# Re-pipelined schedule for the two-layer adjacency GNN: deeper lead, per-half x transfers, and split rank, bias and output stages

A Trainium2 kernel in raw Bass, reviewed for correctness before it was run.

## The reference

~~~python
import numpy as np
import jax
import jax.numpy as jnp
def _softmax(x, axis=-1):
    return jax.nn.softmax(x, axis=axis)
def _gelu(x):
    return jax.nn.gelu(x, approximate=True)
def _silu(x):
    return jax.nn.silu(x)
def _sigmoid(x):
    return jax.nn.sigmoid(x)
def _layernorm(x, axis=-1, eps=1e-05):
    m = jnp.mean(x, axis=axis, keepdims=True)
    v = jnp.var(x, axis=axis, keepdims=True)
    return (x - m) / jnp.sqrt(v + eps)
def _scatter_add(tgt, idx, src, axis=0):
    return tgt.at[idx].add(src)
def _segment_sum(src, seg, n):
    return jax.ops.segment_sum(src, seg, n)
kernel_name = 'mk_adj_preln_d1_adj_r2_ec2c25'
def setup_inputs(seed: int=0):
    np.random.seed(seed)
    _w = jnp.asarray
    def _rec_inputs():
        import jax
        import jax.numpy as jnp
        _gk = jax.random.key(seed)
        x = 7.22e-05 + 1 * jax.random.normal(jax.random.fold_in(_gk, 1), (32, 256, 1024), jnp.float32)
        _w = (1.0 + jnp.arange(256, dtype=jnp.float32)) ** (-0.5)
        _w = _w / _w.mean()
        _pij = jnp.clip(0.03125 * _w[:, None] * _w[None, :], 0.0, 1.0)
        _a = jax.random.uniform(jax.random.fold_in(_gk, 2), (256, 256)) < _pij
        _a = jnp.logical_or(_a, jnp.swapaxes(_a, -1, -2))
        _a = jnp.logical_or(_a, jnp.eye(256, dtype=bool))
        _af = _a.astype(jnp.float32)
        _af = _af * jax.random.uniform(jax.random.fold_in(_gk, 3), (256, 256), jnp.float32, 0.05, 0.0885215)
        adj = _af
        return (x, adj)
    x, adj = _rec_inputs()
    def _L0_gnn_setup():
        import jax, jax.numpy as jnp
        import numpy as np
        B, S, N = (8, 256, 1024)
        HID = 256
        K = 8
        def _construct_adj(x, k):
            Bn, Sn, Nn = x.shape
            fv = x.mean(axis=1)
            nf = fv / jnp.linalg.norm(fv, axis=1, keepdims=True)
            sim = nf[:, :, None] * nf[:, None, :]
            kk = min(k, Nn - 1)
            _, idx = jax.lax.top_k(sim, kk + 1)
            idx = idx[..., 1:]
            b_ix = jnp.arange(Bn)[:, None, None]
            r_ix = jnp.arange(Nn)[None, :, None]
            adj = jnp.zeros((Bn, Nn, Nn), x.dtype).at[b_ix, r_ix, idx].set(1.0)
            adj = jnp.maximum(adj, jnp.swapaxes(adj, 1, 2))
            d = jnp.arange(Nn)
            adj = adj.at[:, d, d].set(1.0)
            return adj
        def _gc(x, adj, W, b):
            deg = adj.sum(axis=2, keepdims=True)
            deg = jnp.where(deg == 0, jnp.ones_like(deg), deg)
            h = x @ W.T + b
            return jnp.einsum('bij,bjh->bih', adj / deg, h)
        key = jax.random.key(seed)
        k0, k1, k2 = jax.random.split(key, 3)
        x = jax.random.normal(k0, (B, S, N), jnp.float32)
        W1 = jax.random.normal(k1, (HID, S), jnp.float32) * 0.02
        b1 = jnp.zeros((HID,), jnp.float32)
        W2 = jax.random.normal(k2, (S, HID), jnp.float32) * 0.02
        b2 = jnp.zeros((S,), jnp.float32)
        return {'x': x, 'W1': W1, 'b1': b1, 'W2': W2, 'b2': b2}
    _L0_gnn_all = _L0_gnn_setup()
    _L0_gnn_in = {k: v for k, v in _L0_gnn_all.items() if k in ('b1', 'b2')}
    del _L0_gnn_all
    return {'x': x, 'adj': adj, 'L0_gnn_b1': _L0_gnn_in['b1'], 'L0_gnn_b2': _L0_gnn_in['b2']}
def reference(x, adj, L0_gnn_b1, L0_gnn_b2):
    import jax
    import jax.numpy as jnp
    def _L0_gnn_ref(x, W1, b1, W2, b2):
        import jax, jax.numpy as jnp
        import numpy as np
        B, S, N = (8, 256, 1024)
        HID = 256
        K = 8
        def _construct_adj(x, k):
            Bn, Sn, Nn = x.shape
            fv = x.mean(axis=1)
            nf = fv / jnp.linalg.norm(fv, axis=1, keepdims=True)
            sim = nf[:, :, None] * nf[:, None, :]
            kk = min(k, Nn - 1)
            _, idx = jax.lax.top_k(sim, kk + 1)
            idx = idx[..., 1:]
            b_ix = jnp.arange(Bn)[:, None, None]
            r_ix = jnp.arange(Nn)[None, :, None]
            adj = jnp.zeros((Bn, Nn, Nn), x.dtype).at[b_ix, r_ix, idx].set(1.0)
            adj = jnp.maximum(adj, jnp.swapaxes(adj, 1, 2))
            d = jnp.arange(Nn)
            adj = adj.at[:, d, d].set(1.0)
            return adj
        def _gc(x, adj, W, b):
            deg = adj.sum(axis=2, keepdims=True)
            deg = jnp.where(deg == 0, jnp.ones_like(deg), deg)
            h = x @ W.T + b
            return jnp.einsum('bij,bjh->bih', adj / deg, h)
        adj = _construct_adj(x, K)
        xr = jnp.swapaxes(x, 1, 2)
        h = jax.nn.relu(_gc(xr, adj, W1, b1))
        h = _gc(h, adj, W2, b2)
        return jnp.swapaxes(h, 1, 2)
    h = jnp.maximum(_layernorm(x, axis=-1), 0.0)
    x = x + _L0_gnn_ref(h, adj, L0_gnn_b1, adj, L0_gnn_b2)
    return x
_drawn_inputs = setup_inputs
def setup_inputs(seed=0):
    import zlib
    import numpy as np
    out = dict(_drawn_inputs(seed))
    spreads = {'L0_gnn_b1': (0.0, 0.403), 'L0_gnn_b2': (0.0, 0.1)}
    factors = {}
    for name, (base, spread) in spreads.items():
        noise = np.random.default_rng([zlib.crc32(name.encode()), seed]).standard_normal(out[name].shape)
        drawn = base * np.exp(spread * noise) if base else spread * noise
        out[name] = jnp.asarray(drawn.astype(out[name].dtype))
    for name, factor in factors.items():
        out[name] = (out[name] * factor).astype(out[name].dtype)
    return out
~~~

## The kernel before

This version passed the check below.

~~~python
import concourse.bass as bass
from concourse import mybir
from contextlib import ExitStack
def adjacency_gnn_kernel(nc, x, adj, b1, b2, out):
    F32 = mybir.dt.float32
    F16 = mybir.dt.float16
    U32 = mybir.dt.uint32
    I32 = mybir.dt.int32
    ALU = mybir.AluOpType
    ACT = mybir.ActivationFunctionType
    AX = mybir.AxisListType
    B, S, N = x.shape
    P = 128
    KT = S // P
    HALF = 512
    NH = N // HALF
    GB = 4
    NG = B // GB
    SLOTS = 2 * GB
    T = 8
    C = T + 1
    DEG = float(T + 1)
    HS = 1024.0
    EPS = 1e-5
    TINY = 2.0 ** -60
    ctx = ExitStack()
    with ctx:
        def sb(name, shape, dt=F32):
            return ctx.enter_context(nc.sbuf_tensor(name, shape, dt))
        def sem(name):
            return ctx.enter_context(nc.semaphore(name))
        x_sb = sb("x_sb", [P, SLOTS, KT, N])
        h_split = sb("h_split", [P, SLOTS, 2, KT, N], F16)
        h_f32 = sb("h_f32", [P, 2, KT, N])
        g_f32 = sb("g_f32", [P, 2, KT, N])
        g_split = sb("g_split", [P, 2, 2, KT, N], F16)
        adj_sb = sb("adj_sb", [P, KT, S])
        w_part = sb("w_part", [P, 2, KT, S], F16)
        w_t = sb("w_t", [P, 2, KT, S], F16)
        ident = sb("ident", [P, P], F16)
        onehot = sb("onehot", [P, 2 * 32], F16)
        eps_t = sb("eps_t", [P, 1])
        b1_t = sb("b1_t", [P, KT])
        b2_t = sb("b2_t", [P, KT])
        setup = sb("setup", [P, 24, KT])
        sc1 = sb("sc1", [P, KT, 2])
        b1p = sb("b1p", [P, KT, 2])
        sc2 = sb("sc2", [P, KT])
        sc2T = sb("sc2T", [P, KT])
        stats = sb("stats", [P, 2, KT, NH, 6])
        meanvar = sb("meanvar", [P, 2, KT, 2])
        std = sb("std", [P, 2, KT])
        nrm = sb("nrm", [P, 5, KT])
        rstd = sb("rstd", [P, 2, KT])
        nmr = sb("nmr", [P, 2, KT])
        h_sum = sb("h_sum", [P, SLOTS, KT])
        g_sum = sb("g_sum", [P, 2, KT])
        fv = sb("fv", [GB, N])
        fv_rest = sb("fv_rest", [GB, N])
        top8 = sb("top8", [GB, 8])
        next8 = sb("next8", [GB, 8])
        rank_idx = sb("rank_idx", [GB, 2, 20], U32)
        fv_min = sb("fv_min", [GB, NG, NH])
        mv_in = sb("mv_in", [P, KT, GB, 2 * C], F16)
        mv_sum = sb("mv_sum", [P, KT, GB, C])
        hub_sum = sb("hub_sum", [P, KT, GB, 2])
        bq = sb("bq", [P, 2, KT, GB, 2])
        gt = sb("gt", [P, KT, GB, T])
        gt_sum = sb("gt_sum", [P, KT, GB])
        d_sum = sb("d_sum", [P, 2, KT, GB])
        q8 = sb("q8", [P, 2, KT, GB])
        q_split = sb("q_split", [P, KT, 2, GB], F16)
        wq = sb("wq", [P, KT, GB])
        bias2 = sb("bias2", [P, 2, KT, GB])
        u2 = sb("u2", [P, 2, KT])
        u_split = sb("u_split", [P, 2, KT, 1], F16)
        ps1 = [ctx.enter_context(nc.psum_tensor(f"ps1_{m}", [P, NH, HALF], F32)) for m in range(KT)]
        ps2 = [ctx.enter_context(nc.psum_tensor(f"ps2_{u}", [P, HALF], F32)) for u in range(2)]
        ps_cs = ctx.enter_context(nc.psum_tensor("ps_cs", [P, HALF], F32))
        ps_mv = ctx.enter_context(nc.psum_tensor("ps_mv", [P, HALF], F32))
        mv1 = ps_mv[:, 0:KT * GB * 2 * C].rearrange("p (m i l j) -> p m i l j", m=KT, i=GB, l=2)
        mv2 = ps_mv[:, 256:256 + KT * 2 * GB].rearrange("p (m l i) -> p m l i", m=KT, l=2)
        consts = sem("consts")
        in_small = sem("in_small")
        setup_dve = sem("setup_dve")
        setup_pool = sem("setup_pool")
        w_split_ready = sem("w_split_ready")
        w_transposed = sem("w_transposed")
        w_ready = sem("w_ready")
        x_in = [sem(f"x_in{s}") for s in range(SLOTS)]
        x_out = [sem(f"x_out{s}") for s in range(SLOTS)]
        s_chain = sem("dve_chain")
        s_var = sem("var_ready")
        s_std = sem("std_ready")
        s_norm = sem("norm_ready")
        s_h = sem("h_ready")
        s_hhi = sem("h_hi_ready")
        s_hlo = sem("h_lo_ready")
        s_cs = sem("colsum_done")
        s_csread = sem("colsum_read")
        s_hubs = sem("hubs_gathered")
        s_mv1 = sem("matvec1_done")
        s_q = sem("q_ready")
        s_bias1 = sem("bias1_ready")
        s_mv2 = sem("matvec2_done")
        s_bias2 = sem("bias2_ready")
        s_gemm1 = sem("gemm1_done")
        s_g = sem("g_ready")
        s_ghi = sem("g_hi_ready")
        s_glo = sem("g_lo_ready")
        s_hubset = sem("hub_columns_set")
        s_gemm2 = sem("gemm2_done")
        s_xb = sem("x_with_bias2")
        s_o = sem("out_ready")
        UN = KT * NH
        def ge(eng, s, v):
            if not isinstance(v, int) or v > 0:
                eng.wait_ge(s, v)
        class At:
            def __init__(self, r, p, i):
                self.i, self.p = i, p
                self.n = 2 * GB * r + GB * p + i
                self.G = 2 * r + p
                self.r = r
                self.slot = GB * p + i
                self.par = i % 2
        def ahead(r, p, i, d):
            t = GB * p + i + d
            a = At(r + t // SLOTS, t % SLOTS // GB, t % GB)
            return a if not isinstance(a.n, int) or 0 <= a.n < B else None
        def run_groups(eng, steps):
            steps(0, 0)
            with eng.Fori(0, NG // 2 - 2) as r:
                steps(r, 1)
                steps(r + 1, 0)
            for r, p in ((NG // 2 - 2, 1), (NG // 2 - 1, 0), (NG // 2 - 1, 1)):
                steps(r, p)
        def nxt(r, p):
            q = (r, 1) if p == 0 else (r + 1, 0)
            return None if isinstance(r, int) and q[0] == NG // 2 else q
        LEAD = 5
        block = ctx.enter_context(nc.Block())
        @block.sync
        def _(sp):
            def load(slot, n):
                sp.dma_start(x_sb[:, slot], x[bass.ds(n, 1)].rearrange("a (k p) n -> p (a k) n", p=P)
                             ).then_inc(x_in[slot], 16)
            sp.dma_start(adj_sb[:, :, :], adj.rearrange("(m p) s -> p m s", p=P)).then_inc(in_small, 16)
            sp.dma_start(b1_t[:, :], b1.rearrange("(m p) -> p m", p=P),
                         allow_slow_non_contiguous=True).then_inc(in_small, 16)
            sp.dma_start(b2_t[:, :], b2.rearrange("(m p) -> p m", p=P),
                         allow_slow_non_contiguous=True).then_inc(in_small, 16)
            for s in range(SLOTS):
                load(s, s)
            def store(a, reload):
                for m in range(KT):
                    sp.wait_ge(s_o, UN * a.n + NH * (m + 1))
                    dst = out[bass.ds(a.n, 1), m * P:(m + 1) * P, :].rearrange("a p n -> p (a n)")
                    sp.dma_start(dst, x_sb[:, a.slot, m]).then_inc(x_out[a.slot], 16)
                if reload:
                    sp.wait_ge(x_out[a.slot], 16 * KT * (a.r + 1))
                    load(a.slot, a.n + SLOTS)
            def steps(r, p):
                for i in range(GB):
                    a = ahead(r, p, i, -1)
                    if a:
                        store(a, not isinstance(a.n, int) or a.n + SLOTS < B)
            run_groups(sp, steps)
            store(At(NG // 2 - 1, 1, GB - 1), False)
            for s in range(SLOTS):
                sp.wait_ge(x_out[s], 16 * KT * (B // SLOTS))
        @block.gpsimd
        def _(pool):
            pool.memset(ident[:, :], 0.0).then_inc(setup_pool, 1)
            pool.memset(onehot[:, :], 0.0).then_inc(setup_pool, 1)
            pool.memset(eps_t[:, :], EPS).then_inc(consts, 1)
            pool.wait_ge(setup_pool, 2)
            pool.affine_select(out=ident[:, :], in_=ident[:, :], compare_op=ALU.not_equal, fill=1.0,
                               base=0, pattern=[[-1, P]], channel_multiplier=1).then_inc(consts, 1)
            pool.memset(onehot[:, 32:33], 1.0).then_inc(consts, 1)
            def h_low(a):
                for k in range(KT):
                    pool.wait_ge(s_hhi, KT * a.n + k + 1)
                    pool.tensor_tensor(h_split[:, a.slot, 1, k], h_f32[:, a.par, k],
                                       h_split[:, a.slot, 0, k], ALU.subtract).then_inc(s_hlo, 1)
            def g_low(a):
                for m in range(KT):
                    pool.wait_ge(s_ghi, KT * a.n + m + 1)
                    pool.tensor_tensor(g_split[:, a.par, 1, m], g_f32[:, a.par, m],
                                       g_split[:, a.par, 0, m], ALU.subtract).then_inc(s_glo, 1)
            pool.wait_ge(setup_dve, 1)
            pool.partition_all_reduce(setup[:, 11, 0:1], setup[:, 10, 0:1], P, bass.bass_isa.ReduceOp.max
                                      ).then_inc(setup_pool, 1)
            for d in range(LEAD):
                h_low(ahead(0, 0, 0, d))
            def steps(r, p):
                for i in range(GB):
                    if b := ahead(r, p, i, LEAD):
                        h_low(b)
                    g_low(At(r, p, i))
            run_groups(pool, steps)
        @block.scalar
        def _(act):
            act.wait_ge(consts, 3)
            def std_dev(a):
                act.wait_ge(s_var, a.n + 1)
                nc.scalar.activation(std[:, a.par], meanvar[:, a.par, :, 1], ACT.Sqrt, bias=eps_t[:, 0:1]
                                     ).then_inc(s_std, 1)
            def h_tiles(a):
                act.wait_ge(s_norm, a.n + 1)
                for k in range(KT):
                    ge(act, s_hlo, KT * (a.n - 2) + k + 1)
                    nc.scalar.activation(h_f32[:, a.par, k], x_sb[:, a.slot, k], ACT.Relu,
                                         bias=nmr[:, a.par, k:k + 1], scale=rstd[:, a.par, k:k + 1],
                                         accum_out=h_sum[:, a.slot, k:k + 1]).then_inc(s_h, 1)
                for k in range(KT):
                    act.wait_ge(s_h, KT * a.n + k + 1)
                    nc.scalar.activation(h_split[:, a.slot, 0, k], h_f32[:, a.par, k], ACT.Copy
                                         ).then_inc(s_hhi, 1)
            def add_bias2(a):
                act.wait_ge(s_bias2, a.G + 1)
                for m in range(KT):
                    nc.scalar.activation(x_sb[:, a.slot, m], x_sb[:, a.slot, m], ACT.Identity,
                                         bias=bias2[:, a.p, m, a.i:a.i + 1]).then_inc(s_xb, 1)
            def g_tiles(a):
                act.wait_ge(s_bias1, a.G + 1)
                for m in range(KT):
                    act.wait_ge(s_gemm1, KT * a.n + m + 1)
                    ge(act, s_glo, KT * (a.n - 2) + m + 1)
                    if m == 0:
                        ge(act, s_hubset, a.n - 1)
                    nc.scalar.activation(g_f32[:, a.par, m], ps1[m][:, :, :].rearrange("p a n -> p (a n)"),
                                         ACT.Relu, bias=bq[:, a.p, m, a.i, 0:1], scale=sc1[:, m, 0:1],
                                         accum_out=g_sum[:, a.par, m:m + 1]).then_inc(s_g, 1)
                ge(act, s_gemm2, UN * (a.n - 1))
                for m in range(KT):
                    act.wait_ge(s_g, KT * a.n + m + 1)
                    nc.scalar.activation(g_split[:, a.par, 0, m], g_f32[:, a.par, m], ACT.Copy
                                         ).then_inc(s_ghi, 1)
            for d in range(LEAD):
                std_dev(ahead(0, 0, 0, d))
                h_tiles(ahead(0, 0, 0, d))
            std_dev(ahead(0, 0, 0, LEAD))
            def steps(r, p):
                for i in range(GB):
                    if b := ahead(r, p, i, LEAD):
                        h_tiles(b)
                    if b := ahead(r, p, i, -1):
                        add_bias2(b)
                    g_tiles(At(r, p, i))
                    if b := ahead(r, p, i, LEAD + 1):
                        std_dev(b)
            run_groups(act, steps)
            add_bias2(At(NG // 2 - 1, 1, GB - 1))
        @block.vector
        def _(dve):
            ch = [0]
            V = nc.vector
            def link(ins):
                ins.then_inc(s_chain, 1)
                ch[0] += 1
                dve.wait_ge(s_chain, ch[0])
            dve.wait_ge(in_small, 48)
            ROWMAX, ROWSUM, CPOW, CINV, BND, BPOW, PINV, PSC, ALPHA, PB = range(10)
            st = lambda j: setup[:, j, :]
            link(V.tensor_reduce(st(ROWMAX), adj_sb[:, :, :], AX.X, ALU.max, apply_absolute_value=True))
            link(V.tensor_reduce(st(ROWSUM), adj_sb[:, :, :], AX.X, ALU.add, apply_absolute_value=True))
            link(V.tensor_scalar(st(ROWMAX), st(ROWMAX), TINY, None, ALU.max))
            link(V.tensor_scalar(st(CPOW).bitcast(I32), st(ROWMAX).bitcast(I32), 0x7F800000, None,
                                 ALU.bitwise_and))
            link(V.reciprocal(st(CINV), st(CPOW)))
            link(V.tensor_scalar(st(CINV), st(CINV), 2.0 ** 13, None, ALU.mult))
            for m in range(KT):
                link(V.tensor_scalar(adj_sb[:, m], adj_sb[:, m], setup[:, CINV, m:m + 1], None, ALU.mult))
            link(V.tensor_copy(w_part[:, 0], adj_sb[:, :, :]))
            link(V.tensor_tensor(w_part[:, 1], adj_sb[:, :, :], w_part[:, 0], ALU.subtract))
            V.tensor_scalar(st(BND), b1_t[:, :], 0.0, None, ALU.add).then_inc(w_split_ready, 1)
            dve.wait_ge(w_split_ready, 1)
            link(V.tensor_reduce(setup[:, BND, :].rearrange("p (m o) -> p m o", o=1),
                                 b1_t[:, :].rearrange("p (m o) -> p m o", o=1), AX.X, ALU.max,
                                 apply_absolute_value=True))
            link(V.scalar_tensor_tensor(st(BND), st(ROWSUM), 32.0, st(BND), ALU.mult, ALU.add))
            link(V.tensor_reduce(setup[:, 10, 0:1], st(BND), AX.X, ALU.max))
            link(V.tensor_scalar(setup[:, 10, 0:1], setup[:, 10, 0:1], TINY, None, ALU.max))
            V.tensor_copy(setup[:, 12, 0:1], setup[:, 10, 0:1]).then_inc(setup_dve, 1)
            dve.wait_ge(setup_pool, 3)
            link(V.tensor_scalar(setup[:, BPOW, 0:1].bitcast(I32), setup[:, 11, 0:1].bitcast(I32),
                                 0x7F800000, None, ALU.bitwise_and))
            link(V.reciprocal(setup[:, PSC, 0:1], setup[:, BPOW, 0:1]))
            link(V.tensor_scalar(setup[:, PSC, 0:1], setup[:, PSC, 0:1], 2.0 ** 11, None, ALU.mult))
            link(V.tensor_scalar(setup[:, PINV, 0:1], setup[:, BPOW, 0:1], 2.0 ** -11, None, ALU.mult))
            psc, pinv = setup[:, PSC, 0:1], setup[:, PINV, 0:1]
            link(V.tensor_scalar(sc1[:, :, 1], st(CPOW), 2.0 ** -13 / HS, psc, ALU.mult, ALU.mult))
            link(V.tensor_scalar(sc1[:, :, 0], sc1[:, :, 1], 1.0 / DEG, None, ALU.mult))
            link(V.tensor_scalar(sc2[:, :], st(CPOW), 2.0 ** -13 / DEG, pinv, ALU.mult, ALU.mult))
            link(V.tensor_scalar(sc2T[:, :], sc2[:, :], float(T), None, ALU.mult))
            for c in range(2):
                link(V.tensor_scalar(b1p[:, :, c], b1_t[:, :], psc, None, ALU.mult))
            dve.wait_ge(w_transposed, 1)
            for w in range(2):
                for m in range(KT):
                    ins = V.tensor_copy(w_t[:, w, :, m * P:(m + 1) * P],
                                        ps1[m][:, w].bitcast(F16)[:, 0:KT * P].rearrange("p (k o) -> p k o", k=KT))
            ins.then_inc(w_ready, 1)
            def bn(a, c):
                dve.wait_ge(x_in[a.slot], 16 * (a.r + 1))
                for k in range(KT):
                    for hf in range(NH):
                        ins = V.bn_stats(stats[:, a.par, k, hf], x_sb[:, a.slot, k, hf * HALF:(hf + 1) * HALF])
                c.link(ins)
                for k in range(KT):
                    ins = V.bn_aggr(meanvar[:, a.par, k], stats[:, a.par, k].rearrange("p h s -> p (h s)"))
                ins.then_inc(s_var, 1)
            def norm(a, c):
                mean, var = meanvar[:, a.par, :, 0], meanvar[:, a.par, :, 1]
                y0, ve, ysq, t1, t2 = (nrm[:, z] for z in range(5))
                dve.wait_ge(s_std, a.n + 1)
                V.reciprocal(y0, std[:, a.par])
                c.link(V.tensor_scalar(ve, var, EPS, None, ALU.add))
                c.link(V.tensor_tensor(ysq, y0, y0, ALU.mult))
                c.link(V.tensor_tensor(t1, ysq, ve, ALU.mult))
                c.link(V.tensor_scalar(t2, t1, -0.5, 1.5, ALU.mult, ALU.add))
                c.link(V.scalar_tensor_tensor(rstd[:, a.par], y0, HS, t2, ALU.mult, ALU.mult))
                V.scalar_tensor_tensor(nmr[:, a.par], mean, -1.0, rstd[:, a.par], ALU.mult, ALU.mult
                                       ).then_inc(s_norm, 1)
            def rank(r, p, c):
                G = 2 * r + p
                dve.wait_ge(s_cs, GB * (G + 1))
                for hf in range(NH):
                    ins = V.tensor_scalar(fv[:, hf * HALF:(hf + 1) * HALF], ps_cs[32 * hf:32 * hf + GB, :],
                                          0.0, None, ALU.add)
                ins.then_inc(s_csread, 1)
                dve.wait_ge(consts, 3)
                dve.wait_ge(s_csread, G + 1)
                idx = rank_idx[:, p]
                c.link(V.max(top8[:, :], fv[:, :]))
                V.max_index(idx[:, 3:11], top8[:, :], fv[:, :])
                c.link(V.match_replace(fv_rest[:, :], top8[:, :], fv[:, :], -1.0))
                c.link(V.max(next8[:, :], fv_rest[:, :]))
                c.link(V.max_index(idx[:, 11:19], next8[:, :], fv_rest[:, :]))
            regs = [dve.alloc_register(f"hub{t}") for t in range(T)]
            def hubs(a):
                dve.load(regs, rank_idx[a.i:a.i + 1, a.p, 4:4 + T])
                return [dve.snap(g, min_val=0, max_val=N - 1) for g in regs]
            def gather(r, p, c):
                G = 2 * r + p
                for i in range(GB):
                    a = At(r, p, i)
                    if i == 0:
                        dve.wait_ge(s_hlo, KT * (a.n + GB))
                        ge(dve, s_mv1, G)
                    V.tensor_scalar(mv_in[:, :, i, T], h_sum[:, a.slot], 1.0 / N, None, ALU.mult)
                    for t, v in enumerate(hubs(a)):
                        ins = V.tensor_copy(mv_in[:, :, i, :].rearrange("p k (l j) -> p l k j", l=2)[:, :, :, t:t + 1],
                                            h_split[:, a.slot, :, :, bass.ds(v, 1)])
                    if i == GB - 1:
                        c.link(ins)
                for i in range(GB):
                    a = At(r, p, i)
                    ins = V.scalar_tensor_tensor(mv_in[:, :, i, C + T], h_sum[:, a.slot], 1.0 / N,
                                                 mv_in[:, :, i, T], ALU.mult, ALU.subtract)
                ins.then_inc(s_hubs, 1)
            def group_chain(r, p, c):
                G = 2 * r + p
                dve.wait_ge(s_mv1, G + 1)
                for m in range(KT):
                    ins = V.tensor_reduce(mv_sum[:, m], mv1[:, m].rearrange("p i l j -> p i j l"), AX.X, ALU.add)
                c.link(ins)
                V.tensor_copy(hub_sum[:, :, :, 1], mv_sum[:, :, :, T])
                c.link(V.tensor_reduce(hub_sum[:, :, :, 0], mv_sum[:, :, :, 0:T], AX.X, ALU.add))
                for m in range(KT):
                    ins = V.tensor_tensor(hub_sum[:, m], hub_sum[:, m],
                                          sc1[:, m:m + 1, :].to_broadcast([P, GB, 2]), ALU.mult)
                c.link(ins)
                for m in range(KT):
                    ins = V.tensor_tensor(bq[:, p, m], hub_sum[:, m],
                                          b1p[:, m:m + 1, :].to_broadcast([P, GB, 2]), ALU.add)
                ins.then_inc(s_bias1, 1)
                dve.wait_ge(s_bias1, G + 1)
                c.link(V.tensor_scalar(bq[:, p, :, :, 1], bq[:, p, :, :, 1], 0.0, None, ALU.max))
                for m in range(KT):
                    for i in range(GB):
                        ins = V.tensor_scalar(gt[:, m, i], mv_sum[:, m, i, 0:T], sc1[:, m, 0:1],
                                              bq[:, p, m, i, 0:1], ALU.mult, ALU.add)
                V.tensor_copy(q_split[:, :, 0, :], bq[:, p, :, :, 1])
                c.link(V.tensor_scalar(q8[:, p], bq[:, p, :, :, 1], float(T), None, ALU.mult))
                c.link(V.tensor_scalar(gt[:, :, :, :], gt[:, :, :, :], 0.0, None, ALU.max))
                V.tensor_tensor(q_split[:, :, 1, :], bq[:, p, :, :, 1], q_split[:, :, 0, :], ALU.subtract
                                ).then_inc(s_q, 1)
                c.link(V.tensor_reduce(gt_sum[:, :, :], gt[:, :, :, :], AX.X, ALU.add))
                c.link(V.tensor_tensor(d_sum[:, p], q8[:, p], gt_sum[:, :, :], ALU.subtract))
            def bias2_chain(r, p, c):
                G = 2 * r + p
                dve.wait_ge(s_mv2, G + 1)
                c.link(V.tensor_reduce(wq[:, :, :], mv2.rearrange("p m l i -> p m i l"), AX.X, ALU.add))
                for m in range(KT):
                    ins = V.tensor_scalar(bias2[:, p, m], wq[:, m], sc2T[:, m:m + 1], b2_t[:, m:m + 1],
                                          ALU.mult, ALU.add)
                ins.then_inc(s_bias2, 1)
            def set_hubs(a, c):
                dve.wait_ge(s_g, KT * (a.n + 1))
                uu = u2[:, 0]
                c.link(V.tensor_tensor(u2[:, 1], g_sum[:, a.par], d_sum[:, a.p, :, a.i], ALU.add))
                c.link(V.scalar_tensor_tensor(u2[:, 0], u2[:, 1], DEG / N, q8[:, a.p, :, a.i],
                                              ALU.mult, ALU.subtract))
                c.link(V.tensor_copy(u_split[:, 0, :, 0], uu))
                c.link(V.tensor_tensor(u_split[:, 1, :, 0], uu, u_split[:, 0, :, 0], ALU.subtract))
                dve.wait_ge(s_glo, KT * (a.n + 1))
                for t, v in enumerate(hubs(a)):
                    ins = V.tensor_copy(g_split[:, a.par, :, :, bass.ds(v, 1)], u_split[:, :, :, :])
                ins.then_inc(s_hubset, 1)
            def output(a, c):
                for u in range(UN):
                    m, hf = divmod(u, NH)
                    dve.wait_ge(s_gemm2, UN * a.n + u + 1)
                    if hf == 0:
                        dve.wait_ge(s_xb, KT * a.n + m + 1)
                    xs = x_sb[:, a.slot, m, hf * HALF:(hf + 1) * HALF]
                    V.scalar_tensor_tensor(xs, ps2[u % 2][:, :], sc2[:, m:m + 1], xs, ALU.mult, ALU.add
                                           ).then_inc(s_o, 1)
            class Chain:
                def __init__(self, n=0):
                    self.n = n
                def link(self, ins):
                    self.n += 1
                    ins.then_inc(s_chain, 1)
                    dve.wait_ge(s_chain, self.n)
                def restart(self):
                    dve.wait_ge(s_chain, self.n)
                    dve.sem_clear(s_chain)
                    self.n = 0
            c = Chain(ch[0])
            for d in range(LEAD):
                bn(ahead(0, 0, 0, d), c)
                norm(ahead(0, 0, 0, d), c)
            bn(ahead(0, 0, 0, LEAD), c)
            rank(0, 0, c)
            gather(0, 0, c)
            group_chain(0, 0, c)
            c.restart()
            def steps(r, p):
                q = nxt(r, p)
                for i in range(GB):
                    if b := ahead(r, p, i, LEAD):
                        norm(b, c)
                    if b := ahead(r, p, i, -1):
                        set_hubs(b, c)
                    if i == 0:
                        bias2_chain(r, p, c)
                    if i == GB - 1 and q:
                        rank(*q, c)
                        gather(*q, c)
                    if b := ahead(r, p, i, -1):
                        output(b, c)
                    if b := ahead(r, p, i, LEAD + 1):
                        bn(b, c)
                    if i == GB - 1 and q:
                        group_chain(*q, c)
                c.restart()
            run_groups(dve, steps)
            a = At(NG // 2 - 1, 1, GB - 1)
            set_hubs(a, c)
            output(a, c)
        @block.tensor
        def _(pe):
            MM = nc.tensor.matmul
            pe.wait_ge(consts, 3)
            pe.wait_ge(w_split_ready, 1)
            for w in range(2):
                for m in range(KT):
                    for k in range(KT):
                        ins = nc.tensor.transpose(
                            ps1[m][:, w].bitcast(F16)[:, k * P:(k + 1) * P],
                            w_part[:, w, m, k * P:(k + 1) * P], ident[:, :])
            ins.then_inc(w_transposed, 1)
            pe.wait_ge(w_ready, 1)
            def colsum(a):
                pe.wait_ge(s_hlo, KT * (a.n + 1))
                if a.i == 0:
                    ge(pe, s_csread, a.G)
                for k in range(KT):
                    for l in range(2):
                        for hf in range(NH):
                            ins = MM(ps_cs[32 * hf:32 * hf + 32, :], onehot[:, 32 - a.i:64 - a.i],
                                     h_split[:, a.slot, l, k, hf * HALF:(hf + 1) * HALF],
                                     start=(a.i == 0 and k == 0 and l == 0),
                                     stop=(a.i == GB - 1 and k == KT - 1 and l == 1))
                ins.then_inc(s_cs, 1)
            PARTS = [(0, (0, 1)), (1, (0,))]
            def gemm1(a):
                pe.wait_ge(s_hlo, KT * (a.n + 1))
                for m in range(KT):
                    ge(pe, s_g, KT * (a.n - 1) + m + 1)
                    for w, ls in PARTS:
                        for k in range(KT):
                            for l in ls:
                                for hf in range(NH):
                                    ins = MM(ps1[m][:, hf], w_t[:, w, k, m * P:(m + 1) * P],
                                             h_split[:, a.slot, l, k, hf * HALF:(hf + 1) * HALF],
                                             start=(w == 0 and k == 0 and l == 0),
                                             stop=(w == 1 and k == KT - 1))
                    ins.then_inc(s_gemm1, 1)
            def gemm2(a):
                pe.wait_ge(s_hubset, a.n + 1)
                for u in range(UN):
                    m, hf = divmod(u, NH)
                    ge(pe, s_o, UN * a.n + u - 1)
                    for w, ls in PARTS:
                        for k in range(KT):
                            for l in ls:
                                ins = MM(ps2[u % 2][:, :], w_t[:, w, k, m * P:(m + 1) * P],
                                         g_split[:, a.par, l, k, hf * HALF:(hf + 1) * HALF],
                                         start=(w == 0 and k == 0 and l == 0),
                                         stop=(w == 1 and k == KT - 1))
                    ins.then_inc(s_gemm2, 1)
            def matvec1(r, p):
                G = 2 * r + p
                pe.wait_ge(s_hubs, G + 1)
                ge(pe, s_bias2, G)
                for m in range(KT):
                    for w in range(2):
                        for k in range(KT):
                            ins = MM(mv1[:, m].rearrange("p i l j -> p (i l j)"),
                                     w_t[:, w, k, m * P:(m + 1) * P],
                                     mv_in[:, k].rearrange("p i j -> p (i j)"),
                                     start=(w == 0 and k == 0), stop=(w == 1 and k == KT - 1))
                ins.then_inc(s_mv1, 1)
            def matvec2(r, p):
                G = 2 * r + p
                pe.wait_ge(s_q, G + 1)
                for m in range(KT):
                    for w in range(2):
                        for k in range(KT):
                            ins = MM(mv2[:, m].rearrange("p l i -> p (l i)"),
                                     w_t[:, w, k, m * P:(m + 1) * P],
                                     q_split[:, k].rearrange("p l i -> p (l i)"),
                                     start=(w == 0 and k == 0), stop=(w == 1 and k == KT - 1))
                ins.then_inc(s_mv2, 1)
            for i in range(GB):
                colsum(At(0, 0, i))
            matvec1(0, 0)
            colsum(ahead(0, 0, 0, GB))
            def steps(r, p):
                for i in range(GB):
                    gemm1(At(r, p, i))
                    if i == 0:
                        matvec2(r, p)
                    if b := ahead(r, p, i, -1):
                        gemm2(b)
                    if b := ahead(r, p, i, LEAD):
                        colsum(b)
                    if i == GB - 1 and nxt(r, p):
                        matvec1(*nxt(r, p))
            run_groups(pe, steps)
            gemm2(At(NG // 2 - 1, 1, GB - 1))
_OUT = ((32, 256, 1024), "float32")
def kernel(x, adj, L0_gnn_b1, L0_gnn_b2):
    import numpy as np
    import concourse.bacc as bacc
    from concourse.bass_utils import run_bass_kernel_spmd
    nc = bacc.Bacc("TRN2", target_bir_lowering=False, num_devices=1)
    arrays, args = {}, []
    for name, a in (("x", x), ("adj", adj), ("b1", L0_gnn_b1), ("b2", L0_gnn_b2)):
        a = np.ascontiguousarray(a)
        arrays[f"in_{name}"] = a
        args.append(nc.dram_tensor(f"in_{name}", a.shape, mybir.dt.from_np(a.dtype), kind="ExternalInput").ap())
    shape, dtype = _OUT
    o = nc.dram_tensor("out_0", shape, mybir.dt.from_np(np.dtype(dtype)), kind="ExternalOutput").ap()
    adjacency_gnn_kernel(nc, *args, o)
    r = run_bass_kernel_spmd(nc, [arrays], core_ids=[0])
    return r.results[0]["out_0"]
~~~

## The change

The change overlaps more work across engines. Normalisation now runs six samples ahead of the first GEMM, and each x slot loads, stores and reloads as two 128-row tiles with their own semaphores. The ranking, group-bias and output stages of the vector engine are cut into smaller pieces, and the PE order is rearranged around them, so that GEMM 2 and the next group's column sums are less often stuck behind long vector chains. Hub indices are fetched before the waits, and the eight small `gt` operations become two multiplies and two broadcast adds.

~~~diff
--- before.py
+++ after.py
@@ -86,10 +86,10 @@
         setup_pool = sem("setup_pool")
         w_split_ready = sem("w_split_ready")
         w_transposed = sem("w_transposed")
         w_ready = sem("w_ready")
-        x_in = [sem(f"x_in{s}") for s in range(SLOTS)]
-        x_out = [sem(f"x_out{s}") for s in range(SLOTS)]
+        x_in = [[sem(f"x_in{s}_{k}") for k in range(KT)] for s in range(SLOTS)]
+        x_out = [[sem(f"x_out{s}_{k}") for k in range(KT)] for s in range(SLOTS)]
         s_chain = sem("dve_chain")
         s_var = sem("var_ready")
         s_std = sem("std_ready")
         s_norm = sem("norm_ready")
@@ -137,39 +137,46 @@
                 steps(r, p)
         def nxt(r, p):
             q = (r, 1) if p == 0 else (r + 1, 0)
             return None if isinstance(r, int) and q[0] == NG // 2 else q
-        LEAD = 5
+        LEAD = 6
         block = ctx.enter_context(nc.Block())
         @block.sync
         def _(sp):
-            def load(slot, n):
-                sp.dma_start(x_sb[:, slot], x[bass.ds(n, 1)].rearrange("a (k p) n -> p (a k) n", p=P)
-                             ).then_inc(x_in[slot], 16)
+            def load(slot, n, k):
+                sp.dma_start(x_sb[:, slot, k], x[bass.ds(n, 1), k * P:(k + 1) * P, :].rearrange("a p n -> p (a n)")
+                             ).then_inc(x_in[slot][k], 16)
+            for k in range(KT):
+                load(0, 0, k)
             sp.dma_start(adj_sb[:, :, :], adj.rearrange("(m p) s -> p m s", p=P)).then_inc(in_small, 16)
             sp.dma_start(b1_t[:, :], b1.rearrange("(m p) -> p m", p=P),
                          allow_slow_non_contiguous=True).then_inc(in_small, 16)
             sp.dma_start(b2_t[:, :], b2.rearrange("(m p) -> p m", p=P),
                          allow_slow_non_contiguous=True).then_inc(in_small, 16)
-            for s in range(SLOTS):
-                load(s, s)
+            for s in range(1, SLOTS):
+                for k in range(KT):
+                    load(s, s, k)
             def store(a, reload):
                 for m in range(KT):
                     sp.wait_ge(s_o, UN * a.n + NH * (m + 1))
                     dst = out[bass.ds(a.n, 1), m * P:(m + 1) * P, :].rearrange("a p n -> p (a n)")
-                    sp.dma_start(dst, x_sb[:, a.slot, m]).then_inc(x_out[a.slot], 16)
+                    sp.dma_start(dst, x_sb[:, a.slot, m]).then_inc(x_out[a.slot][m], 16)
+                    if reload and m > 0:
+                        sp.wait_ge(x_out[a.slot][m - 1], 16 * (a.r + 1))
+                        load(a.slot, a.n + SLOTS, m - 1)
                 if reload:
-                    sp.wait_ge(x_out[a.slot], 16 * KT * (a.r + 1))
-                    load(a.slot, a.n + SLOTS)
+                    sp.wait_ge(x_out[a.slot][KT - 1], 16 * (a.r + 1))
+                    load(a.slot, a.n + SLOTS, KT - 1)
             def steps(r, p):
                 for i in range(GB):
                     a = ahead(r, p, i, -1)
                     if a:
                         store(a, not isinstance(a.n, int) or a.n + SLOTS < B)
             run_groups(sp, steps)
             store(At(NG // 2 - 1, 1, GB - 1), False)
             for s in range(SLOTS):
-                sp.wait_ge(x_out[s], 16 * KT * (B // SLOTS))
+                for m in range(KT):
+                    sp.wait_ge(x_out[s][m], 16 * (B // SLOTS))
         @block.gpsimd
         def _(pool):
             pool.memset(ident[:, :], 0.0).then_inc(setup_pool, 1)
             pool.memset(onehot[:, :], 0.0).then_inc(setup_pool, 1)
@@ -194,11 +201,11 @@
             for d in range(LEAD):
                 h_low(ahead(0, 0, 0, d))
             def steps(r, p):
                 for i in range(GB):
+                    g_low(At(r, p, i))
                     if b := ahead(r, p, i, LEAD):
                         h_low(b)
-                    g_low(At(r, p, i))
             run_groups(pool, steps)
         @block.scalar
         def _(act):
             act.wait_ge(consts, 3)
@@ -239,18 +246,16 @@
                                          ).then_inc(s_ghi, 1)
             for d in range(LEAD):
                 std_dev(ahead(0, 0, 0, d))
                 h_tiles(ahead(0, 0, 0, d))
-            std_dev(ahead(0, 0, 0, LEAD))
             def steps(r, p):
                 for i in range(GB):
-                    if b := ahead(r, p, i, LEAD):
-                        h_tiles(b)
                     if b := ahead(r, p, i, -1):
                         add_bias2(b)
                     g_tiles(At(r, p, i))
-                    if b := ahead(r, p, i, LEAD + 1):
+                    if b := ahead(r, p, i, LEAD):
                         std_dev(b)
+                        h_tiles(b)
             run_groups(act, steps)
             add_bias2(At(NG // 2 - 1, 1, GB - 1))
         @block.vector
         def _(dve):
@@ -302,10 +307,10 @@
                     ins = V.tensor_copy(w_t[:, w, :, m * P:(m + 1) * P],
                                         ps1[m][:, w].bitcast(F16)[:, 0:KT * P].rearrange("p (k o) -> p k o", k=KT))
             ins.then_inc(w_ready, 1)
             def bn(a, c):
-                dve.wait_ge(x_in[a.slot], 16 * (a.r + 1))
-                for k in range(KT):
+                for k in range(KT):
+                    dve.wait_ge(x_in[a.slot][k], 16 * (a.r + 1))
                     for hf in range(NH):
                         ins = V.bn_stats(stats[:, a.par, k, hf], x_sb[:, a.slot, k, hf * HALF:(hf + 1) * HALF])
                 c.link(ins)
                 for k in range(KT):
@@ -322,9 +327,9 @@
                 c.link(V.tensor_scalar(t2, t1, -0.5, 1.5, ALU.mult, ALU.add))
                 c.link(V.scalar_tensor_tensor(rstd[:, a.par], y0, HS, t2, ALU.mult, ALU.mult))
                 V.scalar_tensor_tensor(nmr[:, a.par], mean, -1.0, rstd[:, a.par], ALU.mult, ALU.mult
                                        ).then_inc(s_norm, 1)
-            def rank(r, p, c):
+            def rank_top(r, p, c):
                 G = 2 * r + p
                 dve.wait_ge(s_cs, GB * (G + 1))
                 for hf in range(NH):
                     ins = V.tensor_scalar(fv[:, hf * HALF:(hf + 1) * HALF], ps_cs[32 * hf:32 * hf + GB, :],
@@ -334,8 +339,10 @@
                 dve.wait_ge(s_csread, G + 1)
                 idx = rank_idx[:, p]
                 c.link(V.max(top8[:, :], fv[:, :]))
                 V.max_index(idx[:, 3:11], top8[:, :], fv[:, :])
+            def rank_next(r, p, c):
+                idx = rank_idx[:, p]
                 c.link(V.match_replace(fv_rest[:, :], top8[:, :], fv[:, :], -1.0))
                 c.link(V.max(next8[:, :], fv_rest[:, :]))
                 c.link(V.max_index(idx[:, 11:19], next8[:, :], fv_rest[:, :]))
             regs = [dve.alloc_register(f"hub{t}") for t in range(T)]
@@ -359,9 +366,9 @@
                     a = At(r, p, i)
                     ins = V.scalar_tensor_tensor(mv_in[:, :, i, C + T], h_sum[:, a.slot], 1.0 / N,
                                                  mv_in[:, :, i, T], ALU.mult, ALU.subtract)
                 ins.then_inc(s_hubs, 1)
-            def group_chain(r, p, c):
+            def bias1_chain(r, p, c):
                 G = 2 * r + p
                 dve.wait_ge(s_mv1, G + 1)
                 for m in range(KT):
                     ins = V.tensor_reduce(mv_sum[:, m], mv1[:, m].rearrange("p i l j -> p i j l"), AX.X, ALU.add)
@@ -375,14 +382,17 @@
                 for m in range(KT):
                     ins = V.tensor_tensor(bq[:, p, m], hub_sum[:, m],
                                           b1p[:, m:m + 1, :].to_broadcast([P, GB, 2]), ALU.add)
                 ins.then_inc(s_bias1, 1)
+            def q_chain(r, p, c):
+                G = 2 * r + p
                 dve.wait_ge(s_bias1, G + 1)
                 c.link(V.tensor_scalar(bq[:, p, :, :, 1], bq[:, p, :, :, 1], 0.0, None, ALU.max))
                 for m in range(KT):
-                    for i in range(GB):
-                        ins = V.tensor_scalar(gt[:, m, i], mv_sum[:, m, i, 0:T], sc1[:, m, 0:1],
-                                              bq[:, p, m, i, 0:1], ALU.mult, ALU.add)
+                    ins = V.tensor_scalar(gt[:, m], mv_sum[:, m, :, 0:T], sc1[:, m, 0:1], None, ALU.mult)
+                c.link(ins)
+                for m in range(KT):
+                    V.tensor_tensor(gt[:, m], gt[:, m], bq[:, p, m, :, 0:1].to_broadcast([P, GB, T]), ALU.add)
                 V.tensor_copy(q_split[:, :, 0, :], bq[:, p, :, :, 1])
                 c.link(V.tensor_scalar(q8[:, p], bq[:, p, :, :, 1], float(T), None, ALU.mult))
                 c.link(V.tensor_scalar(gt[:, :, :, :], gt[:, :, :, :], 0.0, None, ALU.max))
                 V.tensor_tensor(q_split[:, :, 1, :], bq[:, p, :, :, 1], q_split[:, :, 0, :], ALU.subtract
@@ -397,22 +407,25 @@
                     ins = V.tensor_scalar(bias2[:, p, m], wq[:, m], sc2T[:, m:m + 1], b2_t[:, m:m + 1],
                                           ALU.mult, ALU.add)
                 ins.then_inc(s_bias2, 1)
             def set_hubs(a, c):
+                columns = hubs(a)
                 dve.wait_ge(s_g, KT * (a.n + 1))
                 uu = u2[:, 0]
                 c.link(V.tensor_tensor(u2[:, 1], g_sum[:, a.par], d_sum[:, a.p, :, a.i], ALU.add))
                 c.link(V.scalar_tensor_tensor(u2[:, 0], u2[:, 1], DEG / N, q8[:, a.p, :, a.i],
                                               ALU.mult, ALU.subtract))
                 c.link(V.tensor_copy(u_split[:, 0, :, 0], uu))
                 c.link(V.tensor_tensor(u_split[:, 1, :, 0], uu, u_split[:, 0, :, 0], ALU.subtract))
                 dve.wait_ge(s_glo, KT * (a.n + 1))
-                for t, v in enumerate(hubs(a)):
+                for t, v in enumerate(columns):
                     ins = V.tensor_copy(g_split[:, a.par, :, :, bass.ds(v, 1)], u_split[:, :, :, :])
                 ins.then_inc(s_hubset, 1)
-            def output(a, c):
+            def output(a, tiles=range(KT)):
                 for u in range(UN):
                     m, hf = divmod(u, NH)
+                    if m not in tiles:
+                        continue
                     dve.wait_ge(s_gemm2, UN * a.n + u + 1)
                     if hf == 0:
                         dve.wait_ge(s_xb, KT * a.n + m + 1)
                     xs = x_sb[:, a.slot, m, hf * HALF:(hf + 1) * HALF]
@@ -432,36 +445,45 @@
             c = Chain(ch[0])
             for d in range(LEAD):
                 bn(ahead(0, 0, 0, d), c)
                 norm(ahead(0, 0, 0, d), c)
-            bn(ahead(0, 0, 0, LEAD), c)
-            rank(0, 0, c)
+            rank_top(0, 0, c)
+            rank_next(0, 0, c)
             gather(0, 0, c)
-            group_chain(0, 0, c)
             c.restart()
             def steps(r, p):
                 q = nxt(r, p)
                 for i in range(GB):
-                    if b := ahead(r, p, i, LEAD):
-                        norm(b, c)
-                    if b := ahead(r, p, i, -1):
-                        set_hubs(b, c)
+                    last, new = ahead(r, p, i, -1), ahead(r, p, i, LEAD)
+                    if last:
+                        set_hubs(last, c)
                     if i == 0:
+                        bias1_chain(r, p, c)
+                    if i == 1:
                         bias2_chain(r, p, c)
                     if i == GB - 1 and q:
-                        rank(*q, c)
+                        rank_next(*q, c)
+                    if new and i != 0:
+                        bn(new, c)
+                    if last:
+                        output(last, (0,))
+                    if i == 0:
+                        q_chain(r, p, c)
+                        if new:
+                            bn(new, c)
+                    if new:
+                        norm(new, c)
+                    if last:
+                        output(last, (1,))
+                    if i == GB - 2 and q:
+                        rank_top(*q, c)
+                    if i == GB - 1 and q:
                         gather(*q, c)
-                    if b := ahead(r, p, i, -1):
-                        output(b, c)
-                    if b := ahead(r, p, i, LEAD + 1):
-                        bn(b, c)
-                    if i == GB - 1 and q:
-                        group_chain(*q, c)
                 c.restart()
             run_groups(dve, steps)
             a = At(NG // 2 - 1, 1, GB - 1)
             set_hubs(a, c)
-            output(a, c)
+            output(a)
         @block.tensor
         def _(pe):
             MM = nc.tensor.matmul
             pe.wait_ge(consts, 3)
@@ -537,21 +559,20 @@
                                      start=(w == 0 and k == 0), stop=(w == 1 and k == KT - 1))
                 ins.then_inc(s_mv2, 1)
             for i in range(GB):
                 colsum(At(0, 0, i))
-            matvec1(0, 0)
             colsum(ahead(0, 0, 0, GB))
             def steps(r, p):
                 for i in range(GB):
                     gemm1(At(r, p, i))
                     if i == 0:
-                        matvec2(r, p)
+                        matvec1(r, p)
+                    if b := ahead(r, p, i, LEAD - 1):
+                        colsum(b)
                     if b := ahead(r, p, i, -1):
                         gemm2(b)
-                    if b := ahead(r, p, i, LEAD):
-                        colsum(b)
-                    if i == GB - 1 and nxt(r, p):
-                        matvec1(*nxt(r, p))
+                    if i == 0:
+                        matvec2(r, p)
             run_groups(pe, steps)
             gemm2(At(NG // 2 - 1, 1, GB - 1))
 _OUT = ((32, 256, 1024), "float32")
 def kernel(x, adj, L0_gnn_b1, L0_gnn_b2):
~~~

## The check

The check is the build for the chip, then a run in the instruction-level simulator with its race detector on. The run must end, and the outputs must be finite and agree with the reference within bounds. The ways it can end:

A. it passes
B. a data race: two accesses to the same memory (SBUF, PSUM or DRAM) that nothing orders, a PSUM bank conflict among them
C. a semaphore race: a wait that different increments can meet, or an increment or clear that is not ordered with a wait and can change what the wait sees
D. deadlock or hang: instructions wait on each other for ever, whether the build finds the cycle, the simulator stops, or the run times out
E. NaN or inf turns up in an output or on the way
F. wrong values: finite, but they differ from the reference by more than the check allows
G. a read of memory that was never written or still holds another tile's data, or an access out of bounds
H. the build refuses the kernel: no space, an operand or instruction that the hardware rules do not allow, or a check of the builder such as low-precision accumulation
I. the chip stops the program with an error

## The review, before the run

Notation: n is the sample of the current step, G its group, i = n mod 4.

**Slot reuse under `LEAD = 6`.** This deserves the least trust. `h_tiles(n+6)` overwrites `h_split` and `h_sum` of sample n-2.
- ACT first runs `g_tiles(n)`, which waits `s_gemm1` to 2n+2. PE order then puts `gemm1(n-2)` and its colsum in the past.
- `g_tiles(n)` also waits `s_bias1 >= G+1`. That follows `matvec1(G)` and so `gather(G)`, which is, or comes after, the last DVE reader of that slot.
- `h_low(n+6)` inherits this through `s_hhi`.

**x_sb.** Reload of tile m waits `x_out[slot][m] >= 16*(r+1)`, after a store that waited `s_o`.
- `output(last,(0,))` then `(1,)` still increments `s_o` in order u = 0..3.
- `bn(n+6)` needs the reload issued by `store(n-2)`. `output(n-2)` finished in DVE step n-1, so this is no cycle.
- Each semaphore has one DMA in flight. The final waits are 16*4 = 64, matching four stores per slot tile.

**Parity buffers (`meanvar`, `std`, `rstd`, `nmr`, `h_f32`).**
- `norm(n+6)` waits `s_std >= n+7`. ACT runs `std_dev(n+6)` after `h_tiles(n+5)`, so the old `rstd`/`nmr` readers are finished.
- `bn`, `std_dev` and `norm` each run 0..5 in the prologue and then n+6, with no gap or repeat.
- `h_f32` is still guarded by `s_hlo` of two samples earlier.

**Deadlock, step n.**
- DVE `norm(n+6)` needs ACT `std_dev(n+6)` after `g_tiles(n)`. That needs `gemm1(n)`, first in the PE step, and `gemm2(n-2)` from the previous step.
- `output(n-1,(0,))` needs units 0 and 1 of `gemm2(n-1)`, behind `colsum(n+5)`. That colsum needs `h_low(n+5)` from Pool step n-1.
- Units 2 and 3 of GEMM 2 need `s_o` at 4(n-1)+1 and +2, both given by `output(...,(0,))`, which precedes `norm`.
- At i=0, `bias1_chain` needs `matvec1`, placed after `gemm1(n)`. `matvec2` waits `s_q`, which `q_chain` raises after `output(last,(0,))`. `bias2_chain` is at i=1.
- ACT's `add_bias2(4G)` comes after that, in its own step i=1, and before the output that needs `s_xb`.

**Column sums and ranking.**
- `colsum(n+5)` finishes group G+1 at i=2, where `rank_top` waits `s_cs >= 4(G+2)`.
- `colsum(4G+8)` waits `s_csread >= G+2`, which that `rank_top` supplies.
- `rank_idx[:, p]` is rewritten at i=2. The last `set_hubs` of the old group with that parity ran at i=0.
- `fv` and `top8` are untouched between `rank_top` and `rank_next`. The unlinked `max_index` is followed by many linked operations before `gather` loads its result.

**PSUM.**
- `ps_mv` is shared: `matvec2` waits `s_q` (after the `mv1` reads), and `matvec1` waits `s_bias2 >= G` (after the `mv2` reads).
- `ps_cs`, `ps1` and `ps2` keep their guards. Bank use remains eight.

**q_chain.**
- The `gt` product is linked before the in-place add, and the `q8` link comes before the `max`.
- `bq[:, p, m, :, 0:1].to_broadcast([P, GB, T])` expands a size-one dimension, as the existing `sc1` broadcast does. Shapes match `gt[:, m]`.
- `d_sum` and `q8` are ready at i=0 and first used for this group at i=1.
- Same arithmetic, so only rounding can differ.

**Registers and chain.**
- `columns = hubs(a)` is snapped, and nothing reloads `regs` before use.
- `c.restart()` brings the count to zero at every group end, so loop trips agree.
- About 62 semaphores are declared, against the 256 on the core, of which some are reserved.

**Tail.**
- New work stops at n=25 (sample 31) and colsum at n=26.
- `rank_top(7)` runs at n=26, and `q` is None in the last group.
- Final `set_hubs`, `output(a)`, `gemm2` and `add_bias2` cover sample 31.

What remains is builder behaviour: the innermost broadcast, and registers held longer in `set_hubs`.

Chances: A 87%, B 4%, C 2%, D 3%, E 0.5%, F 1.5%, G 0.5%, H 1%, I 0.5%.

Forecast: A

## The result

The version passed the check.

## Why

The version passed, so no wait cycle, no unordered access and no operand refusal turned up in the build or the simulated run. The reasons below come from the code. The slips named are not run.

**Column sums ahead of GEMM 2.** In PE step n the order is `gemm1(n)`, then `colsum(b)` with `ahead(r, p, i, LEAD - 1)`, then `gemm2(n-1)`.
- `colsum(n+5)` waits for `h_low(n+5)`. That needs `h_tiles(n+5)`, which needs `norm(n+5)` in DVE step n-1.
- That norm stands behind `output(n-2,(0,))`, which needs `gemm2(n-2)` from PE step n-1 and `add_bias2(n-2)` from ACT step n-1. The chain goes backwards and ends.
- With plain `LEAD`, `colsum(n+6)` would need `norm(n+6)`, behind `output(n-1,(0,))`. That output needs `gemm2(n-1)`, queued behind the colsum. PE and DVE would wait for ever.

**ACT order.** `add_bias2(n-1)` and `g_tiles(n)` now come before `h_tiles(n+6)`. Had `h_tiles` stayed first, it would wait for `norm(n+6)`. That norm stands behind an output that waits on `s_xb`, raised by the `add_bias2` still queued behind `h_tiles`.

**Slot distance.** There are eight slots, so sample n+6 reuses the slot of n-2. `output(n-2,(1,))` ends in DVE step n-1, so the reload can happen before `bn(n+6)` waits. A lead of 7 would make `bn(n+7)` wait on a reload of tile 1 that needs `output(n-1,(1,))`, later in the same DVE step.

For `h_split` and `h_sum`, `g_tiles(n)` waits on `s_gemm1` and `s_bias1`. Together these put `gemm1(n-2)`, its column sum and its group's `gather` before the overwrite.

**Per-tile transfer semaphores.** Tile m-1 is reloaded after `sp.wait_ge(x_out[a.slot][m - 1], 16 * (a.r + 1))`, while the store of tile m may still be in flight. One shared semaphore per slot could not support that wait. The Trainium skill's page "DMA: Bandwidth & Descriptors" says completions of two DMAs in flight on one semaphore can fill the count before the earlier one has landed.

**Group chains.**
- In DVE step i=0, `bias1_chain` precedes `output(last, (0,))`, which precedes `q_chain`.
- `matvec2` is last in PE step i=0 and waits on `s_q`. `bias2_chain` stands in step i=1.
- Left at i=0 in its place before `q_chain`, `bias2_chain` would wait on `matvec2`, which waits on `q_chain` later in the same queue.
- `ps_mv` holds both results. `matvec2` waits on `s_q`, after the reads of `mv1`. `matvec1` waits on `s_bias2`, after the reads of `mv2`.

**Split ranking.** `hubs` reads `4:4 + T`, so its eighth index is column 11, which `rank_next` writes. `rank_next` precedes `gather` in step i=3. `rank_top` at i=2 supplies the `s_csread` that the next group's first column sum needs.

**gt.** The scaling is linked before the in-place broadcast add. The link on the `q8` operation follows both adds and precedes the clamp.

The evidence is one pass with everything in place. It does not show which guards are necessary, nor whether the schedule is faster.

## On a chip

A simulator pass leaves the chip's exact numerics open. The kernel ranks columns by sums built on `ACT.Sqrt` plus one correction step, and the Trainium skill's page "ScalarE: Activation LUTs" reports up to 58 ULP of error for Sqrt over [1,2). The correction is a Newton step for the reciprocal square root, which shrinks that error to about its square, so mainly fp32 rounding is left. A near-tie could still be ranked differently on the chip; that risk is inferred from the page and the code, and neither a chip run nor a timing is shown.

## The review in hindsight

The forecast was right. The deciding step was the walk through the queues of step n, with sample numbers attached to each wait, especially "`output(n-1,(0,))` needs units 0 and 1 of `gemm2(n-1)`, behind `colsum(n+5)`".

That walk left one thing implicit. It stopped, soundly, at an earlier step: "That colsum needs `h_low(n+5)` from Pool step n-1" does not spell out the rest of the chain. The chain continues through ACT's `h_tiles(n+5)` and DVE's `norm(n+5)` to `output(n-2,(0,))` and `gemm2(n-2)`. Written out, it shows that with `colsum` ahead of `gemm2`, `LEAD - 1` is what keeps this order free of a cycle. The conclusion stands, but the margin of one sample went unstated.

The move of `h_tiles` to the end of the ACT step was used for slot reuse (behind `g_tiles`), but its place behind `add_bias2` was not named as needed against a wait cycle. The semaphore total of 62, the slot arithmetic, the tail counts and the shared `ps_mv` bank were all worked out correctly from the code.

## What to carry to other kernels

When a change deepens a pipeline or reorders in-order queues, write each wait with its sample number and follow it until it reaches an earlier step on every engine. A lead that is safe for buffer reuse can still close a wait cycle if one engine consumes the new sample before it finishes the old one. When a transfer is split so that one part is reused before the other has landed, give each part its own semaphore, because partial completions of two DMAs on one semaphore can meet a wait early.
